# A change to a kernel

A Trainium2 kernel in raw Bass. Each change is traced through the code before it is run; then its result is given, and at the end why.

## The inputs

From the reference program:

~~~python
kernel_name = 'mk_vit_tower_postln_d2_tok_img256_r4_d77a67'
~~~

The reference program's inputs, by name, type and shape:

~~~text
x: float32 [8, 1, 1024, 64]
L0_tok_d_gamma_batched: float32 [1024, 1024]
L0_tok_Wq: float32 [64, 64]
L0_tok_bq: float32 [64]
L0_tok_Wk: float32 [64, 64]
L0_tok_bk: float32 [64]
L0_tok_Wv: float32 [64, 64]
L0_tok_bv: float32 [64]
L0_tok_Wo: float32 [64, 64]
L0_tok_bo: float32 [64]
L0_tok_prelu_a: float32 []
L0_attn_in_proj_w: float32 [256, 64]
L0_attn_conv_w: float32 [128, 1, 4]
L0_attn_conv_b: float32 [128]
L0_attn_sel_w: float32 [48, 128]
L0_attn_dt_w: float32 [128, 16]
L0_attn_dt_b: float32 [128]
L0_attn_A: float32 [128, 16]
L0_attn_D_param: float32 [128]
L0_attn_out_w: float32 [64, 128]
L0_ffn_gate_w: float32 [64, 16]
L0_ffn_gate_b: float32 [16]
L0_ffn_w1: float32 [16, 64, 128]
L0_ffn_w2: float32 [16, 64, 128]
L0_ffn_w3: float32 [16, 128, 64]
L1_attn_w_qkv: float32 [192, 64]
L1_attn_w_proj: float32 [64, 64]
L1_attn_b_proj: float32 [64]
L1_attn_rel_bias: float32 [127]
L1_ffn_route_id: int32 [64]
L1_ffn_Wi: float32 [128, 64]
L1_ffn_bi: float32 [128]
L1_ffn_Wr: float32 [2, 16, 128, 128]
L1_ffn_br: float32 [2, 16, 128]
L1_ffn_Ws: float32 [2, 1, 128, 128]
L1_ffn_bs: float32 [2, 1, 128]
L1_ffn_Wo: float32 [64, 128]
L1_ffn_bo: float32 [64]
~~~

## The kernel

This version passes the check below. Parts that the changes do not touch are left out, as marked.

~~~python
from contextlib import ExitStack
import numpy as np
import concourse.bass as bass
from concourse import mybir
F32 = mybir.dt.float32
BF16 = mybir.dt.bfloat16
I32 = mybir.dt.int32
ALU = mybir.AluOpType
ACT = mybir.ActivationFunctionType
AX = mybir.AxisListType
P = 128
B, T, D = 8, 1024, 64
PAIRS = B // 2
NT = T // P
CH = 512
NC = T // CH
HT = NT // NC
NCH = 256
NN = T // NCH
E = 128
NS = 16
NX = 16
HID = 128
WS, H, HD = 64, 8, 8
NW = T // WS
LAYERS = 2
FFN_UNITS = NC * NX
NORM_EARLY = FFN_UNITS - 5
SILU_RING = 11
LEAD = 10
TOP_LATE = 4
UNITS = NC * NT
UNIT_BANK = (0, 2, 6)
PAD = 4
LAGS = 4
MIDDLE_LATE = 3
LOW_LATE = (5, 7)
DT_LATE = (4, 6, 8, 10)
U_LATE = (7, 9, 11, 13)
Y_LATE = (NS + 4, NS + 6)
Y_GATED = (NS + 8, NS + 10)
K_SPLIT = 3
EPS = 1e-5
SUM_STEPS = 6
WCOL = HID + 1
PER = dict(
    x_loaded=16, w_routed=16 * LAYERS * 2 * NT, stored=16,
    q_ps=NC, k_ps=NC, vw_ps=2, q_sb=NC, k_tok_sb=NC, vw_sb=2, scores=UNITS, masked=UNITS, retained=UNITS,
    y_pos=NC, y_neg=NC, h0_ready=NC,
    xin_ps=NC, z_ps=NC, z_ready=2 * NC, xc_ready=2 * NC, sel_ps=2, dt_ps=2, sel_hi=2, sel_read=2, sel_split=1 + NC,
    dt_read=2, dt_exp=2, dt_ln=2, dt_ready=1, dt_late=NN, u_ready=1, u_late=NN,
    b_ps=2 * NS, c_ps=2 * NS, dA_ready=2 * NS, c_sb=2 * NS, dbu_ready=2 * NS, scanned=2 * NS, hc_ready=2 * NS + 1,
    y_summed=2 * NS + 1, y_copied=1, y_read=2 * NC, gated_y=2 * NC,
    logit_ps=1, top_diff=1, top_silu=1, gates_ready=1, gatesT_ps=1, gatesT_sb=1,
    h1_ps=FFN_UNITS, silu_ready=FFN_UNITS, gate_ps=FFN_UNITS, x_gated=FFN_UNITS, h2_ps=FFN_UNITS, hidden=FFN_UNITS,
# ... lines 56 to 63 left out
def build_tower(nc, i, out):
    with ExitStack() as ctx:
        def sb(name, shape, dt=F32):
            return ctx.enter_context(nc.sbuf_tensor(name, shape, dt))
        sem = {n: ctx.enter_context(nc.semaphore(n)) for n in PER}
        loaded = ctx.enter_context(nc.semaphore("loaded"))
        zeroed = ctx.enter_context(nc.semaphore("zeroed"))
        fold_ps = ctx.enter_context(nc.semaphore("fold_ps"))
        fold_sb = ctx.enter_context(nc.semaphore("fold_sb"))
        mix_loaded = ctx.enter_context(nc.semaphore("mix_loaded"))
        decay_loaded = [ctx.enter_context(nc.semaphore(f"decay_loaded{s}")) for s in range(NT)]
        table_loaded = ctx.enter_context(nc.semaphore("table_loaded"))
        w12_loaded = ctx.enter_context(nc.semaphore("w12_loaded"))
        padded = ctx.enter_context(nc.semaphore("padded"))
        conv_folded = ctx.enter_context(nc.semaphore("conv_folded"))
        out_centred = ctx.enter_context(nc.semaphore("out_centred"))
        shared_ready = ctx.enter_context(nc.semaphore("shared_ready"))
        table_ready = ctx.enter_context(nc.semaphore("table_ready"))
        dve_chain = ctx.enter_context(nc.semaphore("dve_chain"))
        act_chain = ctx.enter_context(nc.semaphore("act_chain"))
        pair_done = ctx.enter_context(nc.semaphore("pair_done"))
# ... lines 85 to 106 left out
        ak_bd = sb("ak_bd", [P, P])
        av_bd = sb("av_bd", [P, P])
        fiT = sb("fiT", [P, 2, HID])
        table_dram = nc.dram_tensor("routed_table", (P, LAYERS, NX, WCOL), F32, kind="Internal").ap()
        consts = sb("consts", [P, i["consts"].shape[1]])
        pick = sb("pick", [P, 2 * NS], BF16)
        route = sb("route", [1, B * NT], I32)
# ... lines 114 to 118 left out
        VEC = {n: k for k, n in enumerate(i["vec_names"])}
        def v(name, k=0):
            return vec[:, VEC[name] + k:VEC[name] + k + 1]
# ... lines 122 to 124 left out
        bc = sb("bc", [P, 2, T], BF16)
# ... lines 126 to 129 left out
        work = sb("work", [P, 4 * T + 32])
# ... lines 131 to 133 left out
        xc = sb("xc", [P, 2, T])
# ... lines 135 to 138 left out
        scratch = sb("scratch", [P, 12, T])
# ... lines 140 to 165 left out
        ps = ctx.enter_context(nc.psum_tensor("ps", [P, 8, CH], F32))
        def banks(k, n=2):
            return ps[:, k:k + n, :].rearrange("p a b -> p (a b)")
        block = ctx.enter_context(nc.Block())
        def att_bias(w):
            return sq[:, (w % 2) * CH:(w % 2 + 1) * CH]
        def att_shift(w):
            return rs[:, (w % 2) * CH:(w % 2 + 1) * CH]
        def att_prob(w):
            return xc[:, 0, (w % 2) * CH:(w % 2 + 1) * CH]
        def att_probT(w):
            return zs[:, 0, (w % 2) * CH:(w % 2 + 1) * CH]
        def att_out(m):
            return xc[:, 1, (m % 2) * P:(m % 2 + 1) * P]
        def att_outT(m):
            return zs[:, 1, (m % 2) * P:(m % 2 + 1) * P]
        kb = scratch[:, 0:8].rearrange("p a (w h k) -> p (a w) h k", w=2, h=H)
        DA_BANK = 2
        def dbu_slot(k):
            return scratch[:, 2 + k % 2]
        def c_slot(k):
            return scratch[:, 4 + k % 2]
        def hs_slot(k):
            return scratch[:, 6 + k % 3]
        def hc_slot(k):
            return scratch[:, 9 + k % 3]
        def dt_pos(g):
            return rs if g else scratch[:, 4]
        def dt_neg(g):
            return sq if g else scratch[:, 2]
        def silu_slot(j):
            k = j % SILU_RING
            tile = scratch[:, 3 + k] if k < 9 else work[:, 3 * (k - 9) * T:(3 * (k - 9) + 1) * T]
            return tile.rearrange("p (g t) -> p g t", g=2)
        def hidden_slot(j):
            return scratch[:, j % 2].rearrange("p (g t) -> p g t", g=2)
        def x_gated(j):
            return scratch[:, 2, (j % 2) * CH:(j % 2 + 1) * CH]
        def ffn_in(l, g):
            return scratch[:, 2 * l + g]
        SEL_BANK, DT_BANK = (0, 6), (2, 4)
        RES_BANK = (0, 4, 6, 4)
        VAR_BANKS = ((2, 3, 4, 5), (0, 1, 6, 7), (0, 1, 2, 3), (6, 7, 2, 3))
        def norm_chunk(bank, c):
            return banks(bank)[:, c * NCH:(c + 1) * NCH]
        def res_chunk(k, c):
            return norm_chunk(RES_BANK[k], c)
        def res_bias(k):
            return (None, None, out_bias[:, 0:1], out_bias[:, 1:2])[k]
        R_COUNT = (0, None, None, NC)
        def at(pair, name, n):
            return pair * PER[name] + n
        def link(e, chain, per_pair, pair, count, ins):
            count[0] += 1
            ins.then_inc(chain, 1)
            e.wait_ge(chain, pair * per_pair + count[0])
        @block.sync
        def _(sp):
            sp.wait_ge(zeroed, 1)
            for dst, src in [(wq_bd[0:D, 0:D], i["wq"]), (wq_bd[D:P, D:P], i["wq"]),
# ... lines 226 to 228 left out
                             (sel_dt[:, :], i["sel_dt"]), (dt_wT[:, :], i["dt_wT"]), (consts[:, :], i["consts"])]:
                sp.dma_start(dst, src).then_inc(mix_loaded, 16)
            sp.dma_start(xT[:, :], i["x_first"]).then_inc(sem["x_loaded"], 16)
            sp.wait_ge(zeroed, 2)
            for s in range(NT):
                sp.dma_start(decayT[:, s, :], i["decayT"][:, s, :]).then_inc(decay_loaded[s], 16)
            for dst, src in [
                (in_src[0:D, :], i["in_xT"]), (in_src[D:P, :], i["in_xT"]), (in_x[:, :, :], i["taps"]), (in_z[0:D, :], i["in_zT"]), (in_z[D:P, :], i["in_zT"]), (selT[:, :], i["selT"]),
# ... lines 237 to 243 left out
            ]:
                sp.dma_start(dst, src).then_inc(loaded, 16)
            sp.wait_ge(table_ready, LAYERS)
            sp.dma_start(table_dram, table).then_inc(sem["stored"], 16)
            def move(pair, more):
                sp.wait_ge(sem["h_ready"], at(pair, "h_ready", NN))
                sp.wait_ge(sem["stored"], 16)
                if more:
                    sp.dma_start(xT[:, :], i["x_next"][:, bass.ts(pair, T)]).then_inc(sem["x_loaded"], 16)
                for g in range(2):
                    for j in range(NT):
                        expert = sp.value_load(route[:, bass.ds(pair * (2 * NT) + (g * NT + j), 1)],
                                               min_val=0, max_val=NX - 1)
                        for l in range(LAYERS):
                            sp.dma_start(w_ring[:, l, g, j, :], table_dram[:, l, bass.ds(expert, 1), :])\
                              .then_inc(sem["w_routed"], 16)
                sp.wait_ge(sem["h_ready"], at(pair, "h_ready", 4 * NN))
                sp.dma_start(out[:, bass.ts(pair, T)], h[4][:, :]).then_inc(sem["stored"], 16)
            for pair in range(PAIRS - 1):
                move(pair, True)
            move(PAIRS - 1, False)
            sp.wait_ge(sem["stored"], 16 * (PAIRS + 1))
        @block.gpsimd
        def _(pool):
# ... lines 268 to 290 left out
            pool.tensor_tensor(in_x[:, :, :], in_x[:, :, :],
                               in_src[:, :].unsqueeze(1).to_broadcast([P, LAGS, E]), ALU.mult).then_inc(conv_folded, 1)
            half = D // 2
            pool.tensor_tensor(out_sum, to_model[:, :, 0:half], to_model[:, :, half:D],
# ... lines 295 to 305 left out
                               out_sum[:, :, 0:1].to_broadcast([P, NX + 4, D]),
                               ALU.subtract).then_inc(out_centred, 1)
            for pair in range(PAIRS):
                for g in range(2):
                    for n in range(NS):
                        k = g * NS + n
                        if k in U_LATE:
                            c = U_LATE.index(k)
                            cols = slice(c * NCH, (c + 1) * NCH)
                            pool.wait_ge(sem["dt_late"], at(pair, "dt_late", c + 1))
                            pool.tensor_tensor(u[:, 1, cols], dt[:, 1, cols], xc[:, 1, cols],
                                               ALU.mult).then_inc(sem["u_late"], 1)
                        pool.wait_ge(sem["scanned"], at(pair, "scanned", k + 1))
                        pool.wait_ge(sem["c_sb"], at(pair, "c_sb", k + 1))
                        if k >= 3:
                            pool.wait_ge(sem["y_summed"], at(pair, "y_summed", k - 2))
                        if k < 2 * NS - 1:
                            pool.tensor_tensor(hc_slot(k), hs_slot(k), c_slot(k), ALU.mult).then_inc(sem["hc_ready"], 1)
                for c in range(NC):
                    cols = slice(c * CH, (c + 1) * CH)
                    pool.tensor_tensor(hc_slot(k)[:, cols], hs_slot(k)[:, cols], c_slot(k)[:, cols],
                                       ALU.mult).then_inc(sem["hc_ready"], 1)
                for w in range(NW):
                    pool.wait_ge(sem["row_max"], at(pair, "row_max", w + 1))
                    if w >= 2:
# ... lines 331 to 337 left out
        def _(pe):
# ... lines 339 to 344 left out
            for pair in range(PAIRS):
                mm = pe.matmul
                def norm(k, chunks=range(NN)):
                    for c in chunks:
                        pe.wait_ge(sem["squared"], at(pair, "squared", NN * k + c + 1))
                        mm(ps[:, VAR_BANKS[k][c], 0:NCH], average, sq[:, c * NCH:(c + 1) * NCH], start=True, stop=True)\
                            .then_inc(sem["var_ps"], 1)
# ... lines 352 to 408 left out
                for g in range(2):
# ... lines 410 to 412 left out
                    for c in range(NC):
                        m = mm(ps[:, SEL_BANK[g] + c, :], selT[:, :], xc[:, g, c * CH:(c + 1) * CH], start=True, stop=True)
                    m.then_inc(sem["sel_ps"], 1)
                    for c in range(NC):
                        m = mm(ps[:, DT_BANK[g] + c, :], w_dt[:, :], xc[:, g, c * CH:(c + 1) * CH],
                               start=True, stop=True)
                    m.then_inc(sem["dt_ps"], 1)
                def spread_b(k):
                    g, n = divmod(k, NS)
                    pe.wait_ge(sem["sel_split"], at(pair, "sel_split", 1 + NC * g))
                    pe.wait_ge(sem["dt_read"], at(pair, "dt_read", 1))
                    if k:
                        pe.wait_ge(sem["dbu_ready"], at(pair, "dbu_ready", k))
                    for c in range(NC):
                        m = mm(ps[:, c, :], pick[:, n:n + 1].to_broadcast([P, P]),
                               bc[:, g, c * CH:(c + 1) * CH], start=True, stop=True)
                    m.then_inc(sem["b_ps"], 1)
                def spread_c(k):
                    g, n = divmod(k, NS)
                    if k == 0:
                        pe.wait_ge(sem["dt_read"], at(pair, "dt_read", 2))
                    if k:
                        pe.wait_ge(sem["c_sb"], at(pair, "c_sb", k))
                    for c in range(NC):
                        m = mm(ps[:, 4 + c, :], pick[:, NS + n:NS + n + 1].to_broadcast([P, P]),
                               bc[:, g, c * CH:(c + 1) * CH], start=True, stop=True)
                    m.then_inc(sem["c_ps"], 1)
                def sum_states(k):
                    g, n = divmod(k, NS)
                    pe.wait_ge(sem["hc_ready"], at(pair, "hc_ready", k + 1))
                    if n == 0:
                        pe.wait_ge(sem["sel_read"], at(pair, "sel_read", 2))
                        if g:
                            pe.wait_ge(sem["y_copied"], at(pair, "y_copied", 1))
                    for c in range(NC):
                        if k == 2 * NS - 1 and c:
                            m.then_inc(sem["y_summed"], 1)
                            pe.wait_ge(sem["hc_ready"], at(pair, "hc_ready", 2 * NS + 1))
                        m = mm(ps[:, 6 + c, :], ident, hc_slot(k)[:, c * CH:(c + 1) * CH],
                               start=(n == 0), stop=(n == NS - 1))
                    m.then_inc(sem["y_summed"], 1)
                LAG = 2
                spread_b(0)
                for k in range(2 * NS + LAG):
                    if k + 1 < 2 * NS:
                        spread_b(k + 1)
                    if k < 2 * NS:
                        spread_c(k)
                    if k == 2 * NS:
                        pe.wait_ge(sem["dbu_ready"], at(pair, "dbu_ready", 2 * NS))
                        for c in range(NC):
                            mm(ps[:, c, :], centre, h[0][:, c * CH:(c + 1) * CH], start=True, stop=True)
                    if k >= LAG:
# ... lines 466 to 476 left out
                for t in range(NT):
                    pe.wait_ge(sem["h_ready"], at(pair, "h_ready", t * P // NCH + 1))
                    m = mm(ps[:, 6, t * 2 * NX:(t + 1) * 2 * NX], h[1][:, t * P:(t + 1) * P], gate_bd[:, :],
                           start=True, stop=True)
                m.then_inc(sem["logit_ps"], 1)
                def first(j):
                    c, e = divmod(j, NX)
                    pe.wait_ge(w12_loaded, 16 * 4)
                    if j:
                        pe.wait_ge(sem["silu_ready"], at(pair, "silu_ready", j))
                    for g in range(2):
                        half = slice(D * g, D * g + D)
                        m = mm(ps[:, g, :], w12[half, 0, e, :], h[1][half, c * CH:(c + 1) * CH], start=True, stop=True)
                    m.then_inc(sem["h1_ps"], 1)
                def second(j):
                    e = j % NX
                    pe.wait_ge(sem["x_gated"], at(pair, "x_gated", j + 1))
                    if j:
                        pe.wait_ge(sem["hidden"], at(pair, "hidden", j))
                    for g in range(2):
                        half = slice(D * g, D * g + D)
                        m = mm(ps[:, 2 + g, :], w12[half, 1, e, :], x_gated(j)[half], start=True, stop=True)
                    m.then_inc(sem["h2_ps"], 1)
                def expert_out(j):
                    c, e = divmod(j, NX)
                    pe.wait_ge(sem["hidden"], at(pair, "hidden", j + 1))
                    for g in range(2):
                        m = mm(ps[D * g:D * g + D, 4 + c, :], w3[:, e, :], hidden_slot(j)[:, g, :],
                               start=False, stop=True, skip_group_check=True)
                    m.then_inc(sem["expert_ps"], 1)
                def spread_gate(j):
                    c, e = divmod(j, NX)
                    if j >= 2:
                        pe.wait_ge(sem["x_gated"], at(pair, "x_gated", j - 1))
                    for g in range(2):
                        r = g * NX + e
                        m = mm(ps[D * g:D * g + D, 6 + j % 2, :], pick[:, r:r + 1].to_broadcast([P, D]),
                               gatesT[:, c * CH:(c + 1) * CH], start=True, stop=True)
                    m.then_inc(sem["gate_ps"], 1)
# ... lines 516 to 545 left out
                def att_scores(w):
                    c = w // (NW // NC)
                    pe.wait_ge(sem["q_blocks"], at(pair, "q_blocks", 2 * NC if w else 2))
                    pe.wait_ge(sem["q_zero"], at(pair, "q_zero", 2))
                    pe.wait_ge(sem["k_blocks"], at(pair, "k_blocks", K_SPLIT * (c + 1)))
                    pe.wait_ge(sem["k_blocks_dve"], at(pair, "k_blocks_dve", (H - K_SPLIT) * (c + 1)))
                    if w >= 2:
                        pe.wait_ge(sem["biased"], at(pair, "biased", w - 1))
                    mm(ps[:, w % 2, :], qb[:, w, :], kb[:, w].rearrange("p a b -> p (a b)"), start=True, stop=True)\
                        .then_inc(sem["att_ps"], 1)
                def att_turn(w):
                    if w == 1:
                        pe.wait_ge(sem["k_blocks"], at(pair, "k_blocks", 2 * K_SPLIT))
                    pe.wait_ge(sem["att_exp"], at(pair, "att_exp", w + 1))
                    if w >= 2:
                        pe.wait_ge(sem["probT_sb"], at(pair, "probT_sb", w - 1))
                    for hp in range(H // 2):
                        m = pe.transpose(ps[:, 2 + w % 2, hp * P:(hp + 1) * P],
                                         att_prob(w)[:, hp * P:(hp + 1) * P], ident)
                    m.then_inc(sem["probT_ps"], 1)
                def att_values(w):
                    m2_, ww = divmod(w, 2)
                    pe.wait_ge(sem["probT_sb"], at(pair, "probT_sb", w + 1))
                    pe.wait_ge(sem["v_blocks"], at(pair, "v_blocks", 4))
                    if m2_ >= 2 and ww == 0:
                        pe.wait_ge(sem["outT_sb"], at(pair, "outT_sb", m2_ - 1))
                    o = ps[:, 4 + m2_ % 2, ww * 144:(ww + 1) * 144].rearrange("p (g hp r) -> p g hp r", g=2, hp=H // 2)
                    for hp in range(H // 2):
                        m = mm(o[:, :, hp, :], att_probT(w)[:, hp * P:(hp + 1) * P],
                               vb[:, w, hp].rearrange("p g a b -> p g (a b)"), start=True, stop=True)
                    m.then_inc(sem["pv_ps"], 1)
                def att_out_turn(m_):
                    pe.wait_ge(sem["normed"], at(pair, "normed", 2 * m_ + 2))
                    pe.transpose(ps[:, 4 + m_ % 2, 3 * P:4 * P], att_out(m_), ident).then_inc(sem["outT_ps"], 1)
                def att_proj(m_):
                    pe.wait_ge(sem["outT_sb"], at(pair, "outT_sb", m_ + 1))
                    for ww in range(2):
                        col = (2 * m_ + ww) * WS
                        for g in range(2):
                            m = mm(ps[D * g:D * g + D, 6 + col // CH, col % CH:col % CH + WS], projT[:, ww, :],
                                   att_outT(m_)[:, g * WS:(g + 1) * WS], start=False, stop=True,
                                   skip_group_check=True)
                    m.then_inc(sem["proj_ps"], 1)
# ... lines 589 to 639 left out
        def _(act):
# ... lines 641 to 654 left out
            for pair in range(PAIRS):
                count[0] = 0
                def then(ins):
                    link(act, act_chain, per, pair, count, ins)
                def norm(k, chunks=range(NN)):
                    for c in chunks:
                        if k == 1:
                            act.wait_ge(sem["expert_ps"], at(pair, "expert_ps", NX * (c // (NN // NC) + 1)))
                        elif k == 2:
                            act.wait_ge(sem["proj_ps"], at(pair, "proj_ps", NW // 2))
                        else:
                            act.wait_ge(sem["r_ready"], at(pair, "r_ready", R_COUNT[k] + c // (NN // NC) + 1))
                        act.activation(sq[:, c * NCH:(c + 1) * NCH], res_chunk(k, c), ACT.Square,
                                       bias=res_bias(k) if k >= 2 else 0.0).then_inc(sem["squared"], 1)
                    before = count[0]
                    for c in range(chunks.start, chunks.stop + 1):
                        if c < chunks.stop:
                            act.wait_ge(sem["var_ps"], at(pair, "var_ps", NN * k + c + 1))
                            act.activation(rs[:, c * NCH:(c + 1) * NCH], ps[:, VAR_BANKS[k][c], 0:NCH], ACT.Ln,
                                           bias=v("eps")).then_inc(act_chain, 1)
                        if c > chunks.start:
                            cols = slice((c - 1) * NCH, c * NCH)
                            act.wait_ge(act_chain, pair * per + before + c - chunks.start)
                            act.activation(rs[:, cols], rs[:, cols], ACT.Exp, scale=-0.5).then_inc(sem["rstd"], 1)
                    count[0] += len(chunks)
# ... lines 680 to 687 left out
                for c in range(NC):
# ... lines 689 to 694 left out
                    for g in range(2):
                        act.activation(zs[:, g, cols], ps[:, 4 + 2 * g + c, :], ACT.Silu).then_inc(sem["z_ready"], 1)
                act.preload_act_table_set("natural_log_exp_and_others")
                def first_parts(g):
                    act.wait_ge(sem["sel_ps"], at(pair, "sel_ps", g + 1))
                    act.activation(bc[:, g, :], banks(SEL_BANK[g]), ACT.Copy).then_inc(sem["sel_hi"], 1)
                def dt_above(g):
                    act.wait_ge(sem["dt_ps"], at(pair, "dt_ps", g + 1))
                    act.activation(dt_pos(g), banks(DT_BANK[g]), ACT.Relu, bias=v("dt_b"))
                def dt_size(g):
                    act.activation(dt_neg(g), banks(DT_BANK[g]), ACT.Abs, bias=v("dt_b")).then_inc(sem["dt_read"], 1)
                def exp_dt(g):
                    act.wait_ge(sem["dt_read"], at(pair, "dt_read", g + 1))
                    act.activation(dt_neg(g), dt_neg(g), ACT.Exp, scale=-1.0).then_inc(sem["dt_exp"], 1)
                def log_dt(g):
                    act.wait_ge(sem["dt_exp"], at(pair, "dt_exp", g + 1))
                    act.activation(dt_neg(g), dt_neg(g), ACT.Ln, bias=v("one")).then_inc(sem["dt_ln"], 1)
                def decay(k):
                    if k:
                        act.wait_ge(sem["scanned"], at(pair, "scanned", k))
                    name = "dt_late" if k >= NS else "dt_ready"
                    act.wait_ge(sem[name], at(pair, name, PER[name]))
                    act.activation(banks(DA_BANK), dt[:, k // NS, :], ACT.Exp, scale=v("A", k % NS))\
                       .then_inc(sem["dA_ready"], 1)
                def copy_c(k):
                    act.wait_ge(sem["c_ps"], at(pair, "c_ps", k + 1))
                    if k >= 2:
                        act.wait_ge(sem["hc_ready"], at(pair, "hc_ready", k - 1))
                    act.activation(c_slot(k), banks(4), ACT.Copy).then_inc(sem["c_sb"], 1)
                first_parts(0)
                dt_above(0)
                dt_size(0)
                exp_dt(0)
                log_dt(0)
                first_parts(1)
                dt_above(1)
                dt_size(1)
                decay(0)
                copy_c(0)
                decay(1)
                copy_c(1)
                for k in range(2, 2 * NS):
                    decay(k)
                    if k == 2:
                        exp_dt(1)
                    if k == 3:
                        log_dt(1)
                    if k == NS + 2:
                        act.wait_ge(sem["y_summed"], at(pair, "y_summed", NS))
                        act.activation(y_sum, banks(6), ACT.Copy).then_inc(sem["y_copied"], 1)
                    copy_c(k)
                norm(0)
                for j in range(FFN_UNITS):
                    act.wait_ge(sem["h1_ps"], at(pair, "h1_ps", j + 1))
# ... lines 749 to 754 left out
                    if j == LEAD - 1:
                        act.wait_ge(sem["gatesT_ps"], at(pair, "gatesT_ps", 1))
                        act.activation(gatesT, banks(6), ACT.Copy).then_inc(sem["gatesT_sb"], 1)
                act.preload_act_table_set("natural_log_exp_and_others")
                norm(1, range(NN // NC))
                norm(1, range(NN // NC, NN))
                def q_blocks(c):
                    act.wait_ge(sem["aq_ps"], at(pair, "aq_ps", c + 1))
                    for g in range(2):
                        half = slice(D * g, D * g + D)
                        act.activation(qb[half, NW // NC * c:NW // NC * (c + 1), D * g:D * g + WS],
                                       ps[half, c, :].rearrange("p (a b) -> p a b", b=WS), ACT.Copy,
                                       scale=float(HD) ** -0.5).then_inc(sem["q_blocks"], 1)
# ... lines 768 to 814 left out
        def _(dve):
# ... lines 816 to 822 left out
            for pair in range(PAIRS):
                count, per = [0], DVE_CHAIN
                def then(ins):
                    link(dve, dve_chain, per, pair, count, ins)
                def norm(k, chunks=range(NN)):
                    for c in chunks:
                        cols = slice(c * NCH, (c + 1) * NCH)
                        r = res_chunk(k, c)
                        dve.wait_ge(sem["rstd"], at(pair, "rstd", NN * k + c + 1))
                        if k >= 2:
                            dve.scalar_tensor_tensor(out=h[k + 1][:, cols], in0=r, scalar=res_bias(k), in1=rs[:, cols],
                                                     op0=ALU.add, op1=ALU.mult).then_inc(sem["h_ready"], 1)
                        else:
                            dve.tensor_tensor(h[k + 1][:, cols], r, rs[:, cols], ALU.mult)\
                               .then_inc(sem["h_ready"], 1)
# ... lines 838 to 846 left out
                def shrink(c):
                    cols = slice(c * CH, (c + 1) * CH)
                    dve.wait_ge(sem["y_pos"], at(pair, "y_pos", c + 1))
                    dve.tensor_scalar(y_neg[:, cols], ps[:, 4 + c, :], v("bo_tok"), 0.0,
                                      ALU.add, ALU.min).then_inc(sem["y_neg"], 1)
                    dve.wait_ge(sem["y_neg"], at(pair, "y_neg", c + 1))
                    if c == 0:
                        dve.wait_ge(sem["stored"], at(pair, "stored", 16))
                    dve.scalar_tensor_tensor(out=h[0][:, cols], in0=y_neg[:, cols], scalar=v("prelu"),
                                             in1=y_pos[:, cols], op0=ALU.mult, op1=ALU.add)\
                       .then_inc(sem["h0_ready"], 1)
                for n in range(UNITS):
# ... lines 859 to 866 left out
                    dve.tensor_tensor(scratch[:, n % 4].rearrange("p (g t) -> p g t", g=2), ps[:, b:b + 2, :],
                                      decayT[:, s, c * CH:(c + 1) * CH].unsqueeze(1).to_broadcast([P, 2, CH]),
                                      ALU.mult).then_inc(sem["masked"], 1)
                shrink(1)
                def rest_of(g):
                    return scratch[:, 6] if g == 0 else y_sum
                def sel_rest(g):
                    dve.wait_ge(sem["sel_hi"], at(pair, "sel_hi", g + 1))
                    dve.tensor_tensor(rest_of(g)[D:P], banks(SEL_BANK[g])[D:P], bc[D:P, g, :], ALU.subtract)\
                       .then_inc(sem["sel_read"], 1)
                def split_middle(g):
                    dve.wait_ge(sem["sel_read"], at(pair, "sel_read", g + 1))
                    then(dve.tensor_copy(bc[D:P, g, :], rest_of(g)[D:P]))
                def split_low(g, cols):
                    dve.tensor_tensor(bc[96:P, g, cols], rest_of(g)[96:P, cols], bc[96:P, g, cols], ALU.subtract)\
                       .then_inc(sem["sel_split"], 1)
                dve.wait_ge(out_centred, SUM_STEPS + 2)
                sel_rest(0)
                split_middle(0)
                split_low(0, slice(0, T))
                dve.wait_ge(sem["dt_ln"], at(pair, "dt_ln", 1))
                dve.tensor_tensor(dt[:, 0, :], dt_pos(0), dt_neg(0), ALU.add).then_inc(sem["dt_ready"], 1)
                dve.wait_ge(sem["dt_ready"], at(pair, "dt_ready", 1))
                dve.tensor_tensor(u[:, 0, :], dt[:, 0, :], xc[:, 0, :], ALU.mult).then_inc(sem["u_ready"], 1)
                dve.wait_ge(sem["u_ready"], at(pair, "u_ready", 1))
                def drive(k):
                    dve.wait_ge(sem["b_ps"], at(pair, "b_ps", k + 1))
                    if k >= 2:
                        dve.wait_ge(sem["scanned"], at(pair, "scanned", k - 1))
                    if k == NS:
                        dve.wait_ge(sem["u_late"], at(pair, "u_late", NN))
                    dve.tensor_tensor(dbu_slot(k), u[:, k // NS, :], banks(0), ALU.mult)\
                       .then_inc(sem["dbu_ready"], 1)
                def scan(k):
                    dve.wait_ge(sem["dA_ready"], at(pair, "dA_ready", k + 1))
                    dve.wait_ge(sem["dbu_ready"], at(pair, "dbu_ready", k + 1))
                    if k >= 3:
                        dve.wait_ge(sem["hc_ready"], at(pair, "hc_ready", k - 2))
                    dve.tensor_tensor_scan(hs_slot(k), banks(DA_BANK), dbu_slot(k), 0.0,
                                           ALU.mult, ALU.add).then_inc(sem["scanned"], 1)
                drive(0)
                scan(0)
                sel_rest(1)
                drive(1)
                for k in range(1, 2 * NS):
# ... lines 912 to 919 left out
                    if k in DT_LATE:
# ... lines 921 to 923 left out
                        dve.tensor_tensor(dt[:, 1, cols], dt_pos(1)[:, cols], dt_neg(1)[:, cols],
                                          ALU.add).then_inc(sem["dt_late"], 1)
                    if k in Y_LATE:
                        c = Y_LATE.index(k)
# ... lines 928 to 935 left out
                        dve.wait_ge(sem["y_read"], at(pair, "y_read", c + 1))
                        dve.tensor_tensor(u[:, 0, cols], u[:, 0, cols], zs[:, 0, cols], ALU.mult)\
                           .then_inc(sem["gated_y"], 1)
                for c in range(NC):
                    cols = slice(c * CH, (c + 1) * CH)
                    dve.wait_ge(sem["y_summed"], at(pair, "y_summed", 2 * NS + c))
                    dve.scalar_tensor_tensor(out=u[:, 1, cols], in0=xc[:, 1, cols], scalar=v("D"),
                                             in1=ps[:, 6 + c, :], op0=ALU.mult, op1=ALU.add).then_inc(sem["y_read"], 1)
                    dve.wait_ge(sem["y_read"], at(pair, "y_read", NC + 1 + c))
                    dve.tensor_tensor(u[:, 1, cols], u[:, 1, cols], zs[:, 1, cols], ALU.mult)\
                       .then_inc(sem["gated_y"], 1)
                norm(0)
                def multiply(j):
                    dve.wait_ge(sem["silu_ready"], at(pair, "silu_ready", j + 1))
                    dve.wait_ge(sem["h2_ps"], at(pair, "h2_ps", j + 1))
                    if j >= 2:
                        dve.wait_ge(sem["expert_ps"], at(pair, "expert_ps", j - 1))
                    dve.tensor_tensor(hidden_slot(j), silu_slot(j), ps[:, 2:4, :], ALU.mult).then_inc(sem["hidden"], 1)
                def gate(j):
                    c = j // NX
                    dve.wait_ge(sem["gate_ps"], at(pair, "gate_ps", j + 1))
                    if j >= 2:
                        dve.wait_ge(sem["h2_ps"], at(pair, "h2_ps", j - 1))
                    dve.tensor_tensor(x_gated(j), h[1][:, c * CH:(c + 1) * CH], ps[:, 6 + j % 2, :],
                                      ALU.mult).then_inc(sem["x_gated"], 1)
                dve.wait_ge(sem["logit_ps"], at(pair, "logit_ps", 1))
                G = NT * 2
                def wide(t):
                    return t[:, :].unsqueeze(2).to_broadcast([P, G, NX])
# ... lines 965 to 1005 left out
                def k_blocks(c):
                    dve.wait_ge(sem["k_copied"], at(pair, "k_copied", c + 1))
                    for hh in range(K_SPLIT, H):
                        dve.tensor_scalar(kb[:, NW // NC * c:NW // NC * (c + 1), hh, :],
                                          k_sb[:, c * CH:(c + 1) * CH].rearrange("p (a b) -> p a b", b=WS),
                                          head_mask[:, hh:hh + 1], None, ALU.mult).then_inc(sem["k_blocks_dve"], 1)
# ... lines 1012 to 1067 left out
MIX_LOADS = 11
LOADS = 23
ACT_CHAIN = 16
DVE_CHAIN = 32
def kernel(**a):
# ... lines 1073 to 1079 left out
    def col(x):
        x = x.reshape(-1)
        return _np.concatenate([x] * (P // x.size)).reshape(P, 1)
# ... lines 1083 to 1101 left out
        _np.eye(P, dtype=f32), _np.eye(P, dtype=f32) - same / D, same / D, head,
        _np.broadcast_to(NX - _np.arange(NX, dtype=f32), (P, NX))], axis=1)
    pick = _np.zeros((P, 2 * NS), ml_dtypes.bfloat16)
# ... lines 1105 to 1131 left out
    for name, x in arrays.items():
        x = _np.ascontiguousarray(x)
        maps[f"in_{name}"] = x
        ins[name] = nc.dram_tensor(f"in_{name}", x.shape, _mybir.dt.from_np(x.dtype), kind="ExternalInput").ap()
    ins["vec_names"] = names
    out = nc.dram_tensor("out_0", (P, PAIRS * T), F32, kind="ExternalOutput").ap()
# ... lines 1138 to 1142 left out
~~~

## The check

Each version is built for the chip and then run in the instruction-level simulator with its race detector on. The run must end, and the outputs must be finite and agree with the reference within bounds. A version can fail by a data race, a semaphore race, a deadlock, NaN or inf, wrong values, a read of memory that it has not written, or a refusal by the build. The simulator fills memory that was never written with NaN and refuses most reads of bytes that still belong to an earlier tile. The race detector takes semaphore waits and drains, with what follows from them, as order. Queue order serves between TensorE's matmuls and transposes, except in the row-tile case below; on another engine it does not order a compute instruction's write after an earlier compute instruction's read, whatever the distance. It also counts as data races, when nothing orders them, two engines on one PSUM bank and 32-partition quadrant, reads included; two matmuls from different row tiles of one tiling mode into one bank and quadrant; and two Pool instructions in which different Q7 cores both read or both write the same 16 partitions, the cores being counted from each operand's start partition. A wait on an engine's compute instruction covers its earlier compute instructions. Most reads of SBUF or PSUM bytes last written under another tensor's name are refused, padding included.

## Change 1, to the kernel above

~~~diff
--- before.py
+++ after.py
@@ -37,6 +37,11 @@
 LOW_LATE = (5, 7)
 DT_LATE = (4, 6, 8, 10)
 U_LATE = (7, 9, 11, 13)
+POOL_DRIVES = (5, 9, 13, 17, 21, 25, 29)
+B_ORDER = list(range(2 * NS))
+for _j in POOL_DRIVES:
+    B_ORDER[_j - 1:_j + 1] = [_j, _j - 1]
+C_RING = 4
 Y_LATE = (NS + 4, NS + 6)
 Y_GATED = (NS + 8, NS + 10)
 K_SPLIT = 3
@@ -49,7 +54,9 @@
     y_pos=NC, y_neg=NC, h0_ready=NC,
     xin_ps=NC, z_ps=NC, z_ready=2 * NC, xc_ready=2 * NC, sel_ps=2, dt_ps=2, sel_hi=2, sel_read=2, sel_split=1 + NC,
     dt_read=2, dt_exp=2, dt_ln=2, dt_ready=1, dt_late=NN, u_ready=1, u_late=NN,
-    b_ps=2 * NS, c_ps=2 * NS, dA_ready=2 * NS, c_sb=2 * NS, dbu_ready=2 * NS, scanned=2 * NS, hc_ready=2 * NS + 1,
+    b_ps=2 * NS, dA_ready=2 * NS, dbu_ready=2 * NS - len(POOL_DRIVES), b_copied=len(POOL_DRIVES),
+    dbu_pool=len(POOL_DRIVES), scanned=2 * NS, hc_ready=2 * NS - 1, hc_last=NC,
+    c_rows=2, c_stored=16 * 2, c_loaded0=16 * 8, c_loaded1=16 * 8, c_loaded2=16 * 8, c_loaded3=16 * 8,
     y_summed=2 * NS + 1, y_copied=1, y_read=2 * NC, gated_y=2 * NC,
     logit_ps=1, top_diff=1, top_silu=1, gates_ready=1, gatesT_ps=1, gatesT_sb=1,
     h1_ps=FFN_UNITS, silu_ready=FFN_UNITS, gate_ps=FFN_UNITS, x_gated=FFN_UNITS, h2_ps=FFN_UNITS, hidden=FFN_UNITS,
@@ -107,6 +114,7 @@
         ak_bd = sb("ak_bd", [P, P])
         av_bd = sb("av_bd", [P, P])
         fiT = sb("fiT", [P, 2, HID])
+        c_dram = nc.dram_tensor("c_rows", (2, NS, T), F32, kind="Internal").ap()
         table_dram = nc.dram_tensor("routed_table", (P, LAYERS, NX, WCOL), F32, kind="Internal").ap()
         consts = sb("consts", [P, i["consts"].shape[1]])
         pick = sb("pick", [P, 2 * NS], BF16)
@@ -180,11 +188,19 @@
         def att_outT(m):
             return zs[:, 1, (m % 2) * P:(m % 2 + 1) * P]
         kb = scratch[:, 0:8].rearrange("p a (w h k) -> p (a w) h k", w=2, h=H)
-        DA_BANK = 2
+        def dA_bank(k):
+            return 2 + 2 * (k % 2)
+        b_sb = work[:, 3 * T:4 * T]
+        def drives_up_to(k):
+            return k + 1 - sum(j <= k for j in POOL_DRIVES)
         def dbu_slot(k):
-            return scratch[:, 2 + k % 2]
+            return b_sb if k in POOL_DRIVES else scratch[:, 2 + drives_up_to(k) % 2]
         def c_slot(k):
-            return scratch[:, 4 + k % 2]
+            return scratch[:, (0, 1, 4, 5)[k % C_RING]]
+        def c_landed(pair, k):
+            return sem[f"c_loaded{k % C_RING}"], at(pair, f"c_loaded{k % C_RING}", 16 * (k // C_RING + 1))
+        def c_rows(g):
+            return (work[0:32, 0:T] if g else work[0:32, 3 * T:4 * T])
         def hs_slot(k):
             return scratch[:, 6 + k % 3]
         def hc_slot(k):
@@ -246,6 +262,22 @@
             sp.wait_ge(table_ready, LAYERS)
             sp.dma_start(table_dram, table).then_inc(sem["stored"], 16)
             def move(pair, more):
+                sp.wait_ge(sem["c_rows"], at(pair, "c_rows", 1))
+                sp.dma_start(c_dram[0], c_rows(0)[NS:2 * NS]).then_inc(sem["c_stored"], 16)
+                sp.wait_ge(sem["c_stored"], at(pair, "c_stored", 16))
+                for k in range(2 * NS):
+                    g, n = divmod(k, NS)
+                    if k == 2:
+                        sp.wait_ge(sem["dt_ready"], at(pair, "dt_ready", 1))
+                    if k == C_RING:
+                        sp.wait_ge(sem["c_rows"], at(pair, "c_rows", 2))
+                        sp.dma_start(c_dram[1], c_rows(1)[NS:2 * NS]).then_inc(sem["c_stored"], 16)
+                    if k == NS:
+                        sp.wait_ge(sem["c_stored"], at(pair, "c_stored", 32))
+                    if k >= C_RING:
+                        sp.wait_ge(sem["hc_ready"], at(pair, "hc_ready", k - C_RING + 1))
+                    sp.dma_start(c_slot(k), c_dram[g, n].partition_broadcast(P))\
+                      .then_inc(sem[f"c_loaded{k % C_RING}"], 16)
                 sp.wait_ge(sem["h_ready"], at(pair, "h_ready", NN))
                 sp.wait_ge(sem["stored"], 16)
                 if more:
@@ -306,25 +338,26 @@
                                out_sum[:, :, 0:1].to_broadcast([P, NX + 4, D]),
                                ALU.subtract).then_inc(out_centred, 1)
             for pair in range(PAIRS):
-                for g in range(2):
-                    for n in range(NS):
-                        k = g * NS + n
-                        if k in U_LATE:
-                            c = U_LATE.index(k)
-                            cols = slice(c * NCH, (c + 1) * NCH)
-                            pool.wait_ge(sem["dt_late"], at(pair, "dt_late", c + 1))
-                            pool.tensor_tensor(u[:, 1, cols], dt[:, 1, cols], xc[:, 1, cols],
-                                               ALU.mult).then_inc(sem["u_late"], 1)
-                        pool.wait_ge(sem["scanned"], at(pair, "scanned", k + 1))
-                        pool.wait_ge(sem["c_sb"], at(pair, "c_sb", k + 1))
-                        if k >= 3:
-                            pool.wait_ge(sem["y_summed"], at(pair, "y_summed", k - 2))
-                        if k < 2 * NS - 1:
-                            pool.tensor_tensor(hc_slot(k), hs_slot(k), c_slot(k), ALU.mult).then_inc(sem["hc_ready"], 1)
-                for c in range(NC):
-                    cols = slice(c * CH, (c + 1) * CH)
-                    pool.tensor_tensor(hc_slot(k)[:, cols], hs_slot(k)[:, cols], c_slot(k)[:, cols],
-                                       ALU.mult).then_inc(sem["hc_ready"], 1)
+                for k in range(2 * NS - 1):
+                    if k in U_LATE:
+                        c = U_LATE.index(k)
+                        cols = slice(c * NCH, (c + 1) * NCH)
+                        pool.wait_ge(sem["dt_late"], at(pair, "dt_late", c + 1))
+                        pool.tensor_tensor(u[:, 1, cols], dt[:, 1, cols], xc[:, 1, cols],
+                                           ALU.mult).then_inc(sem["u_late"], 1)
+                    pool.wait_ge(sem["scanned"], at(pair, "scanned", k + 1))
+                    pool.wait_ge(*c_landed(pair, k))
+                    if k >= 3:
+                        pool.wait_ge(sem["y_summed"], at(pair, "y_summed", k - 2))
+                    pool.tensor_tensor(hc_slot(k), hs_slot(k), c_slot(k), ALU.mult).then_inc(sem["hc_ready"], 1)
+                    if k + 4 in POOL_DRIVES:
+                        j = k + 4
+                        pool.wait_ge(sem["u_ready"], at(pair, "u_ready", 1))
+                        if j >= NS:
+                            pool.wait_ge(sem["u_late"], at(pair, "u_late", NN))
+                        n_ = POOL_DRIVES.index(j) + 1
+                        pool.wait_ge(sem["b_copied"], at(pair, "b_copied", n_))
+                        pool.tensor_tensor(b_sb, u[:, j // NS, :], b_sb, ALU.mult).then_inc(sem["dbu_pool"], 1)
                 for w in range(NW):
                     pool.wait_ge(sem["row_max"], at(pair, "row_max", w + 1))
                     if w >= 2:
@@ -417,37 +450,35 @@
                         m = mm(ps[:, DT_BANK[g] + c, :], w_dt[:, :], xc[:, g, c * CH:(c + 1) * CH],
                                start=True, stop=True)
                     m.then_inc(sem["dt_ps"], 1)
-                def spread_b(k):
+                def spread_b(i):
+                    k = B_ORDER[i]
                     g, n = divmod(k, NS)
                     pe.wait_ge(sem["sel_split"], at(pair, "sel_split", 1 + NC * g))
                     pe.wait_ge(sem["dt_read"], at(pair, "dt_read", 1))
-                    if k:
-                        pe.wait_ge(sem["dbu_ready"], at(pair, "dbu_ready", k))
+                    if i:
+                        last = B_ORDER[i - 1]
+                        if last in POOL_DRIVES:
+                            pe.wait_ge(sem["b_copied"], at(pair, "b_copied", POOL_DRIVES.index(last) + 1))
+                        else:
+                            pe.wait_ge(sem["dbu_ready"], at(pair, "dbu_ready", drives_up_to(last)))
                     for c in range(NC):
                         m = mm(ps[:, c, :], pick[:, n:n + 1].to_broadcast([P, P]),
                                bc[:, g, c * CH:(c + 1) * CH], start=True, stop=True)
                     m.then_inc(sem["b_ps"], 1)
-                def spread_c(k):
-                    g, n = divmod(k, NS)
-                    if k == 0:
-                        pe.wait_ge(sem["dt_read"], at(pair, "dt_read", 2))
-                    if k:
-                        pe.wait_ge(sem["c_sb"], at(pair, "c_sb", k))
-                    for c in range(NC):
-                        m = mm(ps[:, 4 + c, :], pick[:, NS + n:NS + n + 1].to_broadcast([P, P]),
-                               bc[:, g, c * CH:(c + 1) * CH], start=True, stop=True)
-                    m.then_inc(sem["c_ps"], 1)
                 def sum_states(k):
                     g, n = divmod(k, NS)
-                    pe.wait_ge(sem["hc_ready"], at(pair, "hc_ready", k + 1))
+                    if k < 2 * NS - 1:
+                        pe.wait_ge(sem["hc_ready"], at(pair, "hc_ready", k + 1))
                     if n == 0:
                         pe.wait_ge(sem["sel_read"], at(pair, "sel_read", 2))
+                        pe.wait_ge(sem["c_rows"], at(pair, "c_rows", 2))
                         if g:
                             pe.wait_ge(sem["y_copied"], at(pair, "y_copied", 1))
                     for c in range(NC):
                         if k == 2 * NS - 1 and c:
                             m.then_inc(sem["y_summed"], 1)
-                            pe.wait_ge(sem["hc_ready"], at(pair, "hc_ready", 2 * NS + 1))
+                        if k == 2 * NS - 1:
+                            pe.wait_ge(sem["hc_last"], at(pair, "hc_last", c + 1))
                         m = mm(ps[:, 6 + c, :], ident, hc_slot(k)[:, c * CH:(c + 1) * CH],
                                start=(n == 0), stop=(n == NS - 1))
                     m.then_inc(sem["y_summed"], 1)
@@ -456,10 +487,8 @@
                 for k in range(2 * NS + LAG):
                     if k + 1 < 2 * NS:
                         spread_b(k + 1)
-                    if k < 2 * NS:
-                        spread_c(k)
                     if k == 2 * NS:
-                        pe.wait_ge(sem["dbu_ready"], at(pair, "dbu_ready", 2 * NS))
+                        pe.wait_ge(sem["dbu_ready"], at(pair, "dbu_ready", PER["dbu_ready"]))
                         for c in range(NC):
                             mm(ps[:, c, :], centre, h[0][:, c * CH:(c + 1) * CH], start=True, stop=True)
                     if k >= LAG:
@@ -710,29 +739,31 @@
                     act.wait_ge(sem["dt_exp"], at(pair, "dt_exp", g + 1))
                     act.activation(dt_neg(g), dt_neg(g), ACT.Ln, bias=v("one")).then_inc(sem["dt_ln"], 1)
                 def decay(k):
-                    if k:
-                        act.wait_ge(sem["scanned"], at(pair, "scanned", k))
+                    if k >= 2:
+                        act.wait_ge(sem["scanned"], at(pair, "scanned", k - 1))
                     name = "dt_late" if k >= NS else "dt_ready"
                     act.wait_ge(sem[name], at(pair, name, PER[name]))
-                    act.activation(banks(DA_BANK), dt[:, k // NS, :], ACT.Exp, scale=v("A", k % NS))\
+                    act.activation(banks(dA_bank(k)), dt[:, k // NS, :], ACT.Exp, scale=v("A", k % NS))\
                        .then_inc(sem["dA_ready"], 1)
-                def copy_c(k):
-                    act.wait_ge(sem["c_ps"], at(pair, "c_ps", k + 1))
-                    if k >= 2:
-                        act.wait_ge(sem["hc_ready"], at(pair, "hc_ready", k - 1))
-                    act.activation(c_slot(k), banks(4), ACT.Copy).then_inc(sem["c_sb"], 1)
+                def copy_b(j):
+                    act.wait_ge(sem["b_ps"], at(pair, "b_ps", B_ORDER.index(j) + 1))
+                    n_ = POOL_DRIVES.index(j)
+                    if n_:
+                        act.wait_ge(sem["scanned"], at(pair, "scanned", POOL_DRIVES[n_ - 1] + 1))
+                    else:
+                        act.wait_ge(sem["c_stored"], at(pair, "c_stored", 16))
+                    act.activation(b_sb, banks(0), ACT.Copy).then_inc(sem["b_copied"], 1)
                 first_parts(0)
                 dt_above(0)
                 dt_size(0)
                 exp_dt(0)
                 log_dt(0)
                 first_parts(1)
+                decay(0)
                 dt_above(1)
                 dt_size(1)
-                decay(0)
-                copy_c(0)
+                act.activation(c_rows(1), banks(SEL_BANK[1])[0:32], ACT.Copy).then_inc(sem["c_rows"], 1)
                 decay(1)
-                copy_c(1)
                 for k in range(2, 2 * NS):
                     decay(k)
                     if k == 2:
@@ -741,8 +772,10 @@
                         log_dt(1)
                     if k == NS + 2:
                         act.wait_ge(sem["y_summed"], at(pair, "y_summed", NS))
+                        act.wait_ge(sem["c_stored"], at(pair, "c_stored", 32))
                         act.activation(y_sum, banks(6), ACT.Copy).then_inc(sem["y_copied"], 1)
-                    copy_c(k)
+                    if k + 2 in POOL_DRIVES:
+                        copy_b(k + 2)
                 norm(0)
                 for j in range(FFN_UNITS):
                     act.wait_ge(sem["h1_ps"], at(pair, "h1_ps", j + 1))
@@ -881,6 +914,8 @@
                     dve.tensor_tensor(bc[96:P, g, cols], rest_of(g)[96:P, cols], bc[96:P, g, cols], ALU.subtract)\
                        .then_inc(sem["sel_split"], 1)
                 dve.wait_ge(out_centred, SUM_STEPS + 2)
+                dve.wait_ge(sem["sel_ps"], at(pair, "sel_ps", 1))
+                dve.tensor_copy(c_rows(0), banks(SEL_BANK[0])[0:32]).then_inc(sem["c_rows"], 1)
                 sel_rest(0)
                 split_middle(0)
                 split_low(0, slice(0, T))
@@ -890,7 +925,9 @@
                 dve.tensor_tensor(u[:, 0, :], dt[:, 0, :], xc[:, 0, :], ALU.mult).then_inc(sem["u_ready"], 1)
                 dve.wait_ge(sem["u_ready"], at(pair, "u_ready", 1))
                 def drive(k):
-                    dve.wait_ge(sem["b_ps"], at(pair, "b_ps", k + 1))
+                    if k in POOL_DRIVES:
+                        return
+                    dve.wait_ge(sem["b_ps"], at(pair, "b_ps", B_ORDER.index(k) + 1))
                     if k >= 2:
                         dve.wait_ge(sem["scanned"], at(pair, "scanned", k - 1))
                     if k == NS:
@@ -899,10 +936,13 @@
                        .then_inc(sem["dbu_ready"], 1)
                 def scan(k):
                     dve.wait_ge(sem["dA_ready"], at(pair, "dA_ready", k + 1))
-                    dve.wait_ge(sem["dbu_ready"], at(pair, "dbu_ready", k + 1))
+                    if k in POOL_DRIVES:
+                        dve.wait_ge(sem["dbu_pool"], at(pair, "dbu_pool", POOL_DRIVES.index(k) + 1))
+                    else:
+                        dve.wait_ge(sem["dbu_ready"], at(pair, "dbu_ready", drives_up_to(k)))
                     if k >= 3:
                         dve.wait_ge(sem["hc_ready"], at(pair, "hc_ready", k - 2))
-                    dve.tensor_tensor_scan(hs_slot(k), banks(DA_BANK), dbu_slot(k), 0.0,
+                    dve.tensor_tensor_scan(hs_slot(k), banks(dA_bank(k)), dbu_slot(k), 0.0,
                                            ALU.mult, ALU.add).then_inc(sem["scanned"], 1)
                 drive(0)
                 scan(0)
@@ -936,6 +976,14 @@
                         dve.wait_ge(sem["y_read"], at(pair, "y_read", c + 1))
                         dve.tensor_tensor(u[:, 0, cols], u[:, 0, cols], zs[:, 0, cols], ALU.mult)\
                            .then_inc(sem["gated_y"], 1)
+                last = 2 * NS - 1
+                dve.wait_ge(sem["scanned"], at(pair, "scanned", 2 * NS))
+                dve.wait_ge(*c_landed(pair, last))
+                dve.wait_ge(sem["y_summed"], at(pair, "y_summed", last - 2))
+                for c in range(NC):
+                    cols = slice(c * CH, (c + 1) * CH)
+                    dve.tensor_tensor(hc_slot(last)[:, cols], hs_slot(last)[:, cols], c_slot(last)[:, cols],
+                                      ALU.mult).then_inc(sem["hc_last"], 1)
                 for c in range(NC):
                     cols = slice(c * CH, (c + 1) * CH)
                     dve.wait_ge(sem["y_summed"], at(pair, "y_summed", 2 * NS + c))
~~~

### Trace

1. The hunks in order.
- Constants: `POOL_DRIVES`, `C_RING = 4`, and `B_ORDER` = 0,1,2,3,5,4,6,7,9,8,…,29,28,30,31.
- `PER`: drops `c_ps`, `c_sb`; `dbu_ready` 25, `hc_ready` 31; adds `b_copied`, `dbu_pool` (7), `hc_last`, `c_rows` (2), `c_stored` (32), `c_loaded0..3` (128).
- New DRAM tensor `c_dram`, shape (2, 16, 1024).
- Helpers: `dA_bank` is 2 or 4; `b_sb = work[:, 3T:4T]`; `c_slot` is scratch 0,1,4,5; `c_rows(0) = work[0:32, 3T:4T]`, `c_rows(1) = work[0:32, 0:T]`.
- SP: two stores to `c_dram`, 32 broadcast loads into `c_slot(k)`.
- Pool: `hc` for k 0..30, seven in-place drives on `b_sb`.
- PE: `spread_b` in `B_ORDER`; `spread_c` removed; `sum_states` waits on `c_rows`, `hc_last`.
- PE: the centre matmuls wait for `dbu_ready` 25.
- ACT: `decay` waits `scanned` k−1 from k = 2; `copy_c` becomes `copy_b`; `decay(0)` moves up; copy of `banks(6)[0:32]`.
- ACT loop: `c_stored` 32 before the `y_sum` copy; `copy_b(k + 2)`.
- DVE: copy of `banks(0)[0:32]` into `c_rows(0)`.
- DVE: `drive` skips pool drives; `scan` waits changed.
- DVE: last `hc` product in two chunks.

2. Counts. `drives_up_to(31)` = 32 − 7 = 25, equal to `PER["dbu_ready"]`. Pool increments `hc_ready` 31 times. Each ring slot takes 8 loads × 16 = 128. `c_landed(pair, 31)` is `c_loaded3` ≥ 16·8 = 128. `c_stored` gets two stores, 32. `y_summed` stays 33. No `then` link is added on ACT or DVE, so the chain constants hold. All agree.

3. Legality. Pool's new operands `b_sb` and `u` are SBUF. DVE's copy has one PSUM input from partition 0 and an fp32 SBUF output. The loads repeat a DRAM source row; the Trainium skill, DMA: Bandwidth & Descriptors, allows a source to repeat. No SBUF tensor is added, and semaphores grow by 9 − 2 = 7. The printed lines show no ground for a refusal.

4. The DVE copy into `c_rows(0)`. PE writes banks 0 and 1 (`SEL_BANK[0] + c`) and increments `sel_ps` to 1. Two readers of quadrant 0 follow in pair 0.
- ACT `first_parts(0)`: `act.wait_ge(sem["sel_ps"], … g + 1)`, then `act.activation(bc[:, g, :], banks(SEL_BANK[g]), ACT.Copy)`, all 128 partitions of banks 0–1, incrementing `sel_hi`.
- DVE: `dve.wait_ge(sem["sel_ps"], … 1)`, then `dve.tensor_copy(c_rows(0), banks(SEL_BANK[0])[0:32])`, quadrant 0 of banks 0–1.

Does DVE wait for ACT's read? Its wait on `sel_hi` ≥ 1 is inside `sel_rest(0)`, the call after the copy. The wait just before is `out_centred`, a Pool count from set-up. Does ACT wait for DVE's copy? `first_parts(0)` holds only the `sel_ps` wait, and the copy cannot start before `sel_ps` reaches 1, so no earlier ACT wait can cover it. Both reads are released by one increment. The Trainium skill, PSUM — Partial Sum Buffer, states that a ScalarE read with a VectorE read on one bank and quadrant collides, and the check counts this as a data race. Finding: an unordered pair on banks 0–1, quadrant 0, on every schedule.

5. Can `c_rows` ≥ 1 on SP be met by ACT's increment instead of DVE's? ACT's copy comes after `decay(0)`, which waits `dt_ready` ≥ 1. DVE increments `dt_ready` on an instruction later than its `c_rows` copy, and a wait covers earlier instructions of that engine. DVE's increment is always first; the moved `decay(0)` closes it.

6. `decay(0)` writes banks 2–3, read by `dt_above(0)` and `dt_size(0)`. The chain `dt_read` 1 → `dt_exp` 1 → `dt_ln` 1 → `dt_ready` 1 puts both reads ahead of the write.

7. `decay(1)` writes `banks(dA_bank(1))` = banks 4–5. `dt_above(1)` and `dt_size(1)` read `banks(DT_BANK[1])` = banks 4–5 just before on ACT. The removed `spread_c(0)` carried the `dt_read` ≥ 2 wait for these banks. `decay(1)` now waits only `dt_ready` ≥ 1, since `k >= 2` is false, and that count predates `dt_size(1)`. ACT's `dt_read` ≥ 2 wait is in `exp_dt(1)`, after `decay(2)`. The check gives no queue order to a write after a read on ACT. Second finding: a data race on banks 4–5, later than step 4.

8. ACT's `c_rows(1)` copy reads banks 6–7, partitions 0–31; `sel_ps` ≥ 2 was waited in `first_parts(1)`. DVE's `sel_rest(1)` reads `[D:P]`, quadrants 2–3, so they do not meet. `sum_states(0)` overwrites banks 6–7 only after `c_rows` ≥ 2. For banks 0–1, `spread_b(0)` waits `sel_split` ≥ 1, which covers the DVE copy.

9. The C ring. Loads 0 and 1 go to scratch 0 and 1, whose earlier contents DVE wrote as `masked`; SP's `c_rows` ≥ 1 follows `sel_ps` ≥ 1, which covers earlier PE reads. Load 2 goes to scratch 4 = `dt_pos(0)`, after `dt_ready` ≥ 1. Load 4 waits `hc_ready` ≥ 1, load 17 waits 14 (hc 13, same slot), load 31 waits 28 (hc 27). Load 16 reads `c_dram[1]` after `c_stored` ≥ 32. The second store is issued after the first's 16 was waited, so the counts are unambiguous.

10. `dbu_slot`. k = 0→scratch 3, 1→2, 3→2, 4→3, 6→2, 7→3, 8→2, 30→2 (24), 31→3 (25). `drive(6)` waits `scanned` ≥ 5, past scan 3; `drive(8)` waits 7, which is scan 6. `drive(1)` overwrites `dt_neg(0)` after the `dt_ready` wait. Every reuse is covered.

11. `b_sb`. `copy_b(5)` waits `c_stored` ≥ 16, so the store has finished reading `c_rows(0)`. `copy_b(9)` waits `scanned` ≥ 6, the scan of k = 5. Pool waits `b_copied`, the scan waits `dbu_pool`. On banks 0–1, `spread_b(4)` (k = 5) waits `dbu_ready` ≥ 4, and `spread_b(5)` (k = 4) waits `b_copied` ≥ 1; ACT and DVE alternate there.

12. A cycle? Pool's drive 5 follows hc 1 and needs `copy_b(5)`, which follows `decay(3)` (`scanned` ≥ 2) and `b_ps` ≥ 5. `spread_b(4)` follows `sum_states(0)` (`hc_ready` ≥ 1) and drive 3 (`scanned` ≥ 2). None needs hc 2. For drive 17, Pool at k = 13 has already issued its fourth `u_late`; `spread_b(16)` needs `hc_ready` ≥ 13 and drive 15. The printed lines form no cycle.

13. The last product waits `scanned` 32, `c_loaded3` 128 and `y_summed` 29, which frees `hc_slot(31)` from sum 28. PE waits `hc_last` per chunk.

14. Left out: the definitions of `y_sum` and other views of `work`, the body of DVE's scan loop, the `pick` fill and the row layout of the selected C values; these are not judged.

15. Weighing. Step 4 is certain on every schedule and occurs in pair 0 right after `sel_ps` reaches 1, before any new DMA or semaphore wait is consumed. Step 7 is also certain, of the same kind, and later. The semaphore suspicion closed in step 5 and no deadlock showed in step 12. The run is expected to stop on a data race between ACT's and DVE's reads of PSUM banks 0–1.

Verdict before the run: it fails with a data race (chance of passing: 3 in 100).

### Result

The version failed with a data race.

~~~text
PsumBankConflict: PSUM bank conflict (core 0): Activation READ(ps) and the earlier DVE READ(ps) both use PSUM bank 0, partitions 0-31, and nothing orders them: the earlier instruction is DVE instruction #30 and engine Activation is only synchronized with DVE instructions through #29.
Prior Instruction I-10199 : DVE TensorCopy wait:S[sel_ps]>=1 out=[dt.float32@work_set+3072:[[4128, 32], [1, 1024]]] in=[dt.float32@ps_set:[[4096, 32], [1, 1024]]]  update:S[c_rows]++1
Current Instruction I-8141 : ACT Activation wait:S[sel_ps]>=1 out=[dt.bfloat16@bc_set:[[2048, 128], [1, 1024]]] in=[dt.float32@ps_set:[[4096, 128], [1, 1024]], 0, 1, 0] func=ActivationFunctionType.Copy  update:S[sel_hi]++1
~~~

## Trying a fix

Step 4 found it: DVE instruction #30 is the added `tensor_copy` into `c_rows(0)`, and I-8141 is ACT's `first_parts(0)`, both released by `sel_ps`. DVE must wait for `sel_hi` first. Step 7's twin on banks 4-5 needs `dt_read` 2 before `decay(1)`.

~~~diff
--- before.py
+++ after.py
@@ -764,4 +764,5 @@
                 dt_size(1)
                 act.activation(c_rows(1), banks(SEL_BANK[1])[0:32], ACT.Copy).then_inc(sem["c_rows"], 1)
+                act.wait_ge(sem["dt_read"], at(pair, "dt_read", 2))
                 decay(1)
                 for k in range(2, 2 * NS):
@@ -915,5 +916,5 @@
                        .then_inc(sem["sel_split"], 1)
                 dve.wait_ge(out_centred, SUM_STEPS + 2)
-                dve.wait_ge(sem["sel_ps"], at(pair, "sel_ps", 1))
+                dve.wait_ge(sem["sel_hi"], at(pair, "sel_hi", 1))
                 dve.tensor_copy(c_rows(0), banks(SEL_BANK[0])[0:32]).then_inc(sem["c_rows"], 1)
                 sel_rest(0)
~~~

`sel_hi` 1 comes from ACT's read of banks 0-1 and already implies `sel_ps` 1, so the copy follows both. `dt_read` 2 comes from `dt_size(1)`, which covers `dt_above(1)` too, before `decay(1)` writes banks 4-5. Both awaited increments precede the waits without needing them, so no cycle or count changes. The remaining risk is a hidden overlap of `work` with left-out views, which the first fault may have masked. Chance of passing: 82 in 100.

The patched version passed the check.

The pass confirms that the two waits together clear every fault the check sees; neither hunk was run alone, and the patched version was not run on a chip. It cures the fault: DVE's copy now follows ACT's read, giving up the overlap that the change allowed, and `decay(1)` follows both reads of banks 4-5. The overlap of `work` feared in the forecast did not show.

## Why change 1 failed

The rule comes from the check's description and from the Trainium skill, PSUM — Partial Sum Buffer: two engines may not use one bank and quadrant at once, reads included. In the original kernel DVE's only printed read of this `sel_ps` result was `sel_rest`, guarded by `sel_hi`. A chip would be harmed where the reads overlap: that page reports status 1004 and wrong read data (not run on a chip).

For step 7, the check's rule is that queue order on ACT does not put a write after an earlier read; the removed `spread_c(0)` had carried that order. That fault alone was not run.

The trace in hindsight. Step 4 decided it, naming both reads, the shared wait and the late `sel_hi` wait. Step 7's fault is closed by the added `dt_read` wait; no message shows it.

One clause of step 15 is false: "before any new DMA or semaphore wait is consumed". DVE's `sel_ps` ≥ 1 wait is itself new and precedes the copy. The counts in steps 2, 3 and 9–13 recount correctly.

Step 9 rested on left-out PE readers of scratch 0 and 1. Step 12 rested on the left-out `sum_states` call and DVE scan loop. The patched version keeps those lines, which settles these doubts and step 14's for the simulator only.

To carry over. When a change adds a PSUM read on one engine, list the other engine's accesses to that bank and quadrant, reads included. Check that a chain of waits orders the new read against each access by another engine, in either direction. A wait by both readers on the producing matmul alone gives no such order.
